# A change to a kernel

A Trainium2 kernel in raw Bass. Each change is traced through the code before it is run; then its result is given, and at the end why.

## The inputs

From the reference program:

~~~python
kernel_name = 'mk_decoder_postln_d1_seqx_r4_4f60dd'
~~~

The reference program's inputs, by name, type and shape:

~~~text
x: float32 [4, 512, 256]
ctx_1024: float32 [4, 512, 256]
L0_attn_q_w: float32 [256, 256]
L0_attn_k_w: float32 [256, 256]
L0_attn_v_w: float32 [256, 256]
L0_attn_b_w: float32 [4, 256]
L0_attn_convq_w: float32 [256, 4]
L0_attn_convk_w: float32 [256, 4]
L0_attn_convv_w: float32 [256, 4]
L0_attn_fir_s: float32 [4, 64, 3]
L0_attn_fir_l: float32 [4, 64, 31]
L0_attn_fir_wd: float32 [4, 64, 64]
L0_attn_g1_w: float32 [512, 316]
L0_attn_g1_b: float32 [512]
L0_attn_g2_w: float32 [20, 512]
L0_attn_g2_b: float32 [20]
L0_attn_value_bias: float32 [4]
L0_attn_log_temp: float32 [4]
L0_attn_floor_logit: float32 [4]
L0_attn_onorm_w: float32 [64]
L0_attn_o_w: float32 [256, 256]
L0_xattn_Wq: float32 [256, 256]
L0_xattn_bq: float32 [256]
L0_xattn_Wk: float32 [256, 256]
L0_xattn_bk: float32 [256]
L0_xattn_Wv: float32 [256, 256]
L0_xattn_bv: float32 [256]
L0_xattn_Wo: float32 [256, 256]
L0_xattn_bo: float32 [256]
L0_ffn_w_gate: int32 [768, 256]
L0_ffn_w_up: int32 [768, 256]
L0_ffn_w_down: int32 [256, 768]
~~~

## The kernel

This version passes the check below. Parts that the changes do not touch are left out, as marked.

~~~python
from contextlib import ExitStack
import numpy as np
import concourse.bass as bass
from concourse import mybir
F32 = mybir.dt.float32
I32 = mybir.dt.int32
ALU = mybir.AluOpType
ACT = mybir.ActivationFunctionType
AX = mybir.AxisListType
P = 128
B, L, D = 4, 512, 256
H, DK = 4, 64
KT = D // P
TT = L // P
BT = B * TT
NJ = L // DK
CONV_K, FIR_S, FIR_L, FIR_W = 4, 3, 31, 64
LEVELS = 7
GH = 2 * D
NG = 5
HID = 768
MF = HID // P
XH, XD = 16, 16
TOPK = 6
PIECE = 8
NPIECE = D // PIECE
PER_BATCH = NPIECE // B
TOEP_BUFS = 4
HALF = L // 2
BIG = 3.0e38
# ... lines 31 to 67 left out
LATE_CONST = ("dft", "idft")
class Signal:
    def __init__(self, sem, per_round, base=0):
        self.sem, self.n, self.base = sem, per_round, base
    def at(self, rnd, k):
        return rnd * self.n + (self.base + k)
def carve(arena, sizes, at=0):
# ... lines 75 to 88 left out
def over_last(ap, n):
    return ap.unsqueeze(len(ap.shape)).broadcast_to(list(ap.shape) + [n])
def over_tiles(ap, n):
    return ap.unsqueeze(1).broadcast_to([ap.shape[0], n] + list(ap.shape[1:]))
def layer_norm(dve, scratch, b, x, buf, sig, summed, dst, done):
# ... lines 94 to 107 left out
def layer(nc, dr, out):
    ctx = ExitStack()
    with ctx:
        def sb(name, shape, dt=F32):
            return ctx.enter_context(nc.sbuf_tensor(name, shape, dt))
        def signals(stage, names, from_one):
            return {n: Signal(ctx.enter_context(nc.semaphore(f"{n}_{stage}")), k, int(n in from_one))
                    for n, k in names.items()}
        bank = [ctx.enter_context(nc.psum_tensor(f"bank{i}", [P, 512], F32)) for i in range(8)]
# ... lines 117 to 122 left out
        const = {n: sb("c_" + n, [P, w]) for n, w in const_shapes.items()}
# ... lines 124 to 150 left out
        first_loaded = Signal(ctx.enter_context(nc.semaphore("first_loaded")), 0)
        late_loaded = Signal(ctx.enter_context(nc.semaphore("late_loaded")), 0)
        loaded = Signal(ctx.enter_context(nc.semaphore("loaded")), 0)
        ready = Signal(ctx.enter_context(nc.semaphore("ready")), 0)
# ... lines 155 to 161 left out
        def tap_one(nc, acc, src, m, j):
            return nc.vector.scalar_tensor_tensor(out=acc[:, j:L], in0=src[:, 0:L - j],
                                                  scalar=conv_w[:, m, CONV_K - 1 - j:CONV_K - j], in1=acc[:, j:L],
                                                  op0=ALU.mult, op1=ALU.add)
        with nc.Block() as block:
# ... lines 167 to 170 left out
                def load_xT(b):
                    sp.dma_start(A1["xT"], dr["xT"][b].rearrange("(k p) t -> p k t", p=P)).then_inc(s1["xT_in"].sem, 16)
                def load(dst, src):
                    sp.dma_start(dst, src).then_inc(loaded.sem, 16)
                    n_loads[0] += 1
# ... lines 176 to 202 left out
            def _(pe):
                def project(b):
                    pe.wait_ge(s1["xT_in"].sem, s1["xT_in"].at(b, 16))
                    for m in range(KT):
                        for k in range(KT):
                            i = nc.tensor.matmul(bank[m][:], qkv_w[:, k, (m + 4) * P:(m + 5) * P], A1["xT"][:, k, :],
                                                 start=(k == 0), stop=(k == KT - 1))
                        i.then_inc(s1["proj"].sem, 1)
                def turn(b, more):
                    pe.wait_ge(s1["silu"].sem, s1["silu"].at(b, 2))
                    for w in range(4):
                        pe.wait_ge(s1["v_out"].sem, s1["v_out"].at(b, w - 3) if w == 3 else s1["v_out"].at(b, 0))
                        for j in range(2):
                            for k in range(KT):
# ... lines 217 to 220 left out
                    if more:
                        pe.wait_ge(s1["conv"].sem, s1["conv"].at(b, 6))
                        project(b + 1)
                    pe.wait_ge(s1["sh_conv"].sem, s1["sh_conv"].at(b, 6))
# ... lines 225 to 238 left out
            def _(act):
                a = nc.scalar.activation
                act.wait_ge(first_loaded.sem, 16 * 4)
                with act.Fori(0, B) as b:
                    for m in range(KT):
                        act.wait_ge(s1["proj"].sem, s1["proj"].at(b, m + 1))
                        a(A1["acc"][:, m, :], bank[m][:], ACT.Copy, scale=conv_w[:, m + 4, CONV_K - 1:CONV_K])\
                            .then_inc(s1["tap_last"].sem, 1)
                    for m in range(KT):
                        act.wait_ge(s1["conv"].sem, s1["conv"].at(b, 3 * m + 3))
                        a(A1["vT"][:, m, DK:], A1["acc"][:, m, :], ACT.Silu).then_inc(s1["silu"].sem, 1)
                    for w in range(4):
                        act.wait_ge(s1["v_turned"].sem, s1["v_turned"].at(b, w + 1))
# ... lines 252 to 261 left out
            def _(dve):
# ... lines 263 to 266 left out
                with dve.Fori(0, B) as b:
                    for m in range(KT):
                        for j in range(1, CONV_K):
                            if j == 1:
                                dve.wait_ge(s1["tap_last"].sem, s1["tap_last"].at(b, m + 1))
                            else:
                                dve.wait_ge(s1["conv"].sem, s1["conv"].at(b, 3 * m + j - 1))
                            tap_one(nc, A1["acc"][:, m, :], bank[m], m + 4, j).then_inc(s1["conv"].sem, 1)
                    dve.wait_ge(s1["silu"].sem, s1["silu"].at(b, 2))
                    for k in range(KT):
                        for j in range(FIR_S):
# ... lines 278 to 295 left out
            def _(pool):
                g = nc.gpsimd
                g.memset(A1["vT"][:, 0, 0:DK], 0.0).then_inc(s1["pads"].sem, 1)
                g.memset(A1["vT"][:, 1, 0:DK], 0.0).then_inc(s1["pads"].sem, 1)
                g.memset(half_exp[:, 0, :], -0.5).then_inc(s1["pads"].sem, 1)
                g.memset(half_exp[:, 1, :], 0.5).then_inc(s1["pads"].sem, 1)
        WL = B * NJ * D
        wl = arena[:, 0:WL].rearrange("p (j c) -> p j c", c=D)
        TOEP = 2 * DK * PIECE
        toep = [arena[:, WL + i * TOEP:WL + (i + 1) * TOEP].rearrange("p (f c) -> p f c", c=PIECE) for i in range(TOEP_BUFS)]
        A2 = carve(arena, {
            "xT": (KT, L), "acc": (4, L), "qT": (KT, L), "kT": (KT, L), "k_tok": (TT, D), "v_sc": (TT, D),
            "AL": (TT, H, P), "ALT": (TT, H, P), "atT": (TT, H, P), "X": (TT, H, P), "Z": (TT, H, P // 2), "U": (D,),
            "S": (2, KT, P), "ss": (32,), "rn": (2, TT, H), "rec": (16,), "th": (16,), "C": (TT, H)},
            at=WL + TOEP_BUFS * TOEP)
        A2["XT"] = A2["AL"]
        A2["sq"] = A2["ALT"].rearrange("p t h c -> p t (h c)")
        k_sq = A2["ALT"].rearrange("p t h c -> p (t h c)")[:, 0:TT * D]
        free_2 = ("o_out",)
        s2 = signals(2, {
            "xT_in": 16, "proj": 4, "tap_last": 4, "conv": 12, "silu": 4, "squares": 2, "beta_mm": 1, "ssq_mm": 1, "k_sums": 2,
            "k_turned": 2, "k_out": 2, "beta_th": 1, "ss_eps": 2, "norms": 1, "c_steps": 3, "gram": 4, "a_scaled": 16,
            "attn_mm": 8, "attn_out": 8, "v_scaled": 1, "x_first": 8, "a_turned": 4, "at_out": 4, "z_mm": 12,
            "z_out": 12, "w_mm": 12, "x_out": 12, "x_turned": 28, "xt_out": 24, "xt_last": 4, "ks_mm": 3, "r_out": 3,
            "u_mm": 4, "u_out": 4, "s_mm": 3, "s_out": 3, "o_mm": 4, "o_out": 4, "fir_mm": PER_BATCH,
            "fir_out": PER_BATCH}, free_2)
        toep_in = [Signal(ctx.enter_context(nc.semaphore(f"toep_in{i}")), 32 * PER_BATCH // TOEP_BUFS)
                   for i in range(TOEP_BUFS)]
        TURN_BANKS = (6, 7)
        turn_bank = lambda i: bank[TURN_BANKS[i % 2]]
        pair_half = lambda first, t: bank[first + t // 2][:, (t % 2) * D:(t % 2 + 1) * D]
        ATTN_STEPS = 2 * TT
        def evens(ap, k):
            return ap.rearrange("p h (g two s) -> p (h g) two s", two=2, s=1 << k)[:, :, 0, :]
        with nc.Block() as block:
            @block.sync
            def _(sp):
                for n in free_2:
                    sp.sem_inc(s2[n].sem, 1)
                def load_xT(b):
                    sp.dma_start(A2["xT"], dr["xT"][b].rearrange("(k p) t -> p k t", p=P)).then_inc(s2["xT_in"].sem, 16)
                def load_toep(i, piece):
                    for f in range(2):
                        src = dr[("toep_w", "toep_l")[f]][piece]
                        src = bass.AP(src.tensor, src.offset, [[PIECE, P], [1, DK * PIECE]])
                        sp.dma_start(toep[i][:, f * DK:(f + 1) * DK, :].rearrange("p f c -> p (f c)"), src)\
                            .then_inc(toep_in[i].sem, 16)
                def round_(b, more):
                    if more:
                        sp.wait_ge(s2["beta_mm"].sem, s2["beta_mm"].at(b, 1))
                        load_xT(b + 1)
                    for n in range(PER_BATCH):
                        if more or n + TOEP_BUFS < PER_BATCH:
                            sp.wait_ge(s2["fir_mm"].sem, s2["fir_mm"].at(b, n + 1))
                            load_toep(n % TOEP_BUFS, b * PER_BATCH + (n + TOEP_BUFS))
# ... lines 351 to 353 left out
                with sp.Fori(0, B - 1) as b:
                    round_(b, True)
                round_(B - 1, False)
            @block.tensor
            def _(pe):
                mm = nc.tensor.matmul
                def project(b, m, dst):
                    if m == 0:
                        pe.wait_ge(s2["xT_in"].sem, s2["xT_in"].at(b, 16))
                    for k in range(KT):
                        i = mm(dst[:], qkv_w[:, k, m * P:(m + 1) * P], A2["xT"][:, k, :],
                               start=(k == 0), stop=(k == KT - 1))
                    i.then_inc(s2["proj"].sem, 1)
                def side_step(b, n, more):
                    if n == 0:
                        pe.wait_ge(s2["ss_eps"].sem, s2["ss_eps"].at(b, 2))
                    elif n <= ATTN_STEPS:
                        pe.wait_ge(s2["attn_out"].sem, s2["attn_out"].at(b, n))
                    elif more:
                        pe.wait_ge(s2["conv"].sem, s2["conv"].at(b + 1, 3 * (n - ATTN_STEPS)))
                    if n < ATTN_STEPS:
                        t, e = n // 2, n % 2
                        r = DK * e
                        for k in range(KT):
                            i = mm(bank[2][:, k * P:(k + 1) * P], A2["kT"][r:r + DK, k, t * P:(t + 1) * P],
                                   A2["qT"][r:r + DK, k, t * P:(t + 1) * P], start=True, stop=True)
                        i.then_inc(s2["attn_mm"].sem, 1)
                    elif more:
                        project(b + 1, n - ATTN_STEPS, bank[2])
                def beta(b):
                    for t in range(TT):
                        for k in range(KT):
                            i = mm(bank[2][:, t * H:(t + 1) * H], A2["xT"][:, k, t * P:(t + 1) * P], beta_w[:, k, :],
                                   start=(k == 0), stop=(k == KT - 1))
                    i.then_inc(s2["beta_mm"].sem, 1)
                def filter_piece(b, n):
                    pe.wait_ge(toep_in[n % TOEP_BUFS].sem, toep_in[n % TOEP_BUFS].at(b, 32 * (n // TOEP_BUFS + 1)))
                    if n:
                        pe.wait_ge(s2["fir_out"].sem, s2["fir_out"].at(b, n))
                    for c in range(PIECE):
                        i = mm(bank[3][:, c * B * NJ:(c + 1) * B * NJ], toep[n % TOEP_BUFS][:, :, c],
                               v_win[:, :, b * (PER_BATCH * PIECE) + (n * PIECE + c)], start=True, stop=True)
                    i.then_inc(s2["fir_mm"].sem, 1)
                def turn_free(b, i):
                    i -= 2
                    if i < 0:
                        pe.wait_ge(s2["a_scaled"].sem, s2["a_scaled"].at(b, H * TT))
                        return
                    if i < TT:
                        pe.wait_ge(s2["at_out"].sem, s2["at_out"].at(b, i + 1))
                    elif i < TT + 24:
                        pe.wait_ge(s2["xt_out"].sem, s2["xt_out"].at(b, i + 1 - TT))
                    else:
                        pe.wait_ge(s2["xt_last"].sem, s2["xt_last"].at(b, i + 1 - TT - 24))
                def turn_x(b, k, t):
                    n = TT * k + t
                    if k == 0:
                        pe.wait_ge(s2["x_first"].sem, s2["x_first"].at(b, 2 * t + 2))
                    else:
                        pe.wait_ge(s2["x_out"].sem, s2["x_out"].at(b, n // 2 - 1))
                    turn_free(b, TT + n)
                    for h in range(H):
                        i = nc.tensor.transpose(turn_bank(TT + n)[:, h * P:(h + 1) * P], A2["X"][:, t, h, :], ident[:])
                    i.then_inc(s2["x_turned"].sem, 1)
                def round_(b, more):
                    filter_piece(b, 0)
                    pe.wait_ge(s2["silu"].sem, s2["silu"].at(b, 2))
                    pe.wait_ge(s2["o_out"].sem, s2["o_out"].at(b, 0))
                    for i2 in range(2):
                        for t in range(2):
                            for k in range(KT):
                                i = nc.tensor.transpose(bank[4 + i2][:, t * D + k * P:t * D + (k + 1) * P],
                                                        A2["kT"][:, k, (2 * i2 + t) * P:(2 * i2 + t + 1) * P], ident[:])
                        i.then_inc(s2["k_turned"].sem, 1)
                    pe.wait_ge(s2["k_out"].sem, s2["k_out"].at(b, 2))
                    for t in range(TT):
                        if t >= 2:
                            pe.wait_ge(s2["a_scaled"].sem, s2["a_scaled"].at(b, H * (t - 1)))
                        for h in range(H):
                            r, k = DK * (h % 2), h // 2
                            kk = A2["kT"][r:r + DK, k, t * P:(t + 1) * P]
                            i = mm(bank[4 + 2 * (t % 2) + h % 2][:, k * P:(k + 1) * P], kk, kk, start=True, stop=True)
                        i.then_inc(s2["gram"].sem, 1)
                    pe.wait_ge(s2["squares"].sem, s2["squares"].at(b, 2))
                    pe.wait_ge(s2["beta_th"].sem, s2["beta_th"].at(b, 1))
                    for m in range(KT):
                        for t in range(TT):
                            c = 16 + t * H + 2 * m
                            i = mm(bank[2][:, c:c + 2], A2["sq"][:, m + 2, t * P:(t + 1) * P], const["heads"][:],
                                   start=True, stop=True)
                    i.then_inc(s2["ssq_mm"].sem, 1)
                    for t in range(TT):
                        pe.wait_ge(s2["a_scaled"].sem, s2["a_scaled"].at(b, H * (t + 1)))
                        turn_free(b, t)
                        for h in range(H):
                            i = nc.tensor.transpose(turn_bank(t)[:, h * P:(h + 1) * P], A2["AL"][:, t, h, :], ident[:])
                        i.then_inc(s2["a_turned"].sem, 1)
                    filter_piece(b, 1)
                    for k in range(1, LEVELS):
                        for t in range(TT):
                            n = TT * (k - 1) + t
                            if k == 1:
                                pe.wait_ge(s2["x_first"].sem, s2["x_first"].at(b, 2 * t + 2))
                                pe.wait_ge(s2["at_out"].sem, s2["at_out"].at(b, t + 1))
                            else:
                                pe.wait_ge(s2["x_out"].sem, s2["x_out"].at(b, n // 2 - 1))
                            for h in range(H):
                                i = mm(pair_half(0, t)[:, h * DK:(h + 1) * DK], A2["ALT"][:, t, h, :],
                                       A2["X"][:, t, h, :].rearrange("p (g two s) -> p g two s", two=2, s=1 << k)[:, :, 0, :],
                                       start=True, stop=True)
                            if t % 2:
                                i.then_inc(s2["z_mm"].sem, 1)
                                turn_x(b, k - 1, t - 1)
                                turn_x(b, k - 1, t)
                                side_step(b, 2 * (k - 1) + t // 2, more)
                        for t in range(TT):
                            n = TT * (k - 1) + t
                            pe.wait_ge(s2["z_out"].sem, s2["z_out"].at(b, n // 2 + 1))
                            pe.wait_ge(s2["xt_out"].sem, s2["xt_out"].at(b, n + 1))
                            for h in range(H):
                                i = mm(pair_half(4, t)[:, h * DK:(h + 1) * DK], A2["XT"][:, t, h, :], A2["Z"][:, t, h, :],
                                       start=True, stop=True)
                            if t % 2:
                                i.then_inc(s2["w_mm"].sem, 1)
                        filter_piece(b, 1 + k)
                    for t in range(TT):
                        turn_x(b, LEVELS - 1, t)
                    for t in range(TT):
                        tok = slice(t * P, (t + 1) * P)
                        if t:
                            pe.wait_ge(s2["s_out"].sem, s2["s_out"].at(b, t))
                            if t == 1:
                                if more:
                                    pe.wait_ge(s2["conv"].sem, s2["conv"].at(b + 1, 12))
                                else:
                                    pe.wait_ge(s2["attn_out"].sem, s2["attn_out"].at(b, 2 * TT))
                            for p in range(KT):
                                i = mm(bank[2][:, p * P:(p + 1) * P], A2["kT"][:, p, tok], A2["S"][:, t % 2, p, :],
                                       start=True, stop=True)
                            i.then_inc(s2["ks_mm"].sem, 1)
                            pe.wait_ge(s2["r_out"].sem, s2["r_out"].at(b, t))
                            pe.wait_ge(s2["u_out"].sem, s2["u_out"].at(b, t))
                        else:
                            pe.wait_ge(s2["v_scaled"].sem, s2["v_scaled"].at(b, 1))
                            pe.wait_ge(s2["x_out"].sem, s2["x_out"].at(b, 12))
                        pe.wait_ge(s2["xt_last"].sem, s2["xt_last"].at(b, t + 1))
                        rhs = A2["v_sc"][:, t, :]
                        for h in range(H):
                            i = mm(bank[4][:, h * DK:(h + 1) * DK], A2["XT"][:, t, h, :], rhs[:, h * DK:(h + 1) * DK],
                                   start=True, stop=True)
                        i.then_inc(s2["u_mm"].sem, 1)
                        pe.wait_ge(s2["u_out"].sem, s2["u_out"].at(b, t + 1))
                        if t < TT - 1:
                            for p in range(KT):
                                i = mm(bank[5][:, p * P:(p + 1) * P], A2["k_tok"][:, t, p * P:(p + 1) * P],
                                       A2["U"][:, p * P:(p + 1) * P], start=(t == 0 and p == 0),
                                       stop=(t == TT - 2 and p == KT - 1), skip_group_check=True)
                            i.then_inc(s2["s_mm"].sem, 1)
                        if t == 0:
                            pe.wait_ge(s2["attn_out"].sem, s2["attn_out"].at(b, 2 * TT))
                        if t >= 2:
                            pe.wait_ge(s2["o_out"].sem, s2["o_out"].at(b, t - 1))
                        else:
                            pe.wait_ge(s2["xt_last"].sem, s2["xt_last"].at(b, TT))
                        if t:
                            for p in range(KT):
                                mm(bank[6 + t % 2][:, p * P:(p + 1) * P], A2["qT"][:, p, tok], A2["S"][:, t % 2, p, :],
                                   start=(p == 0), stop=False, skip_group_check=True)
                        for h in range(H):
                            i = mm(bank[6 + t % 2][:, h * DK:(h + 1) * DK], A2["atT"][:, t, h, :],
                                   A2["U"][:, h * DK:(h + 1) * DK], start=(t == 0 and h == 0), stop=(h == H - 1),
                                   skip_group_check=True)
                        i.then_inc(s2["o_mm"].sem, 1)
                    pe.wait_ge(s2["fir_out"].sem, s2["fir_out"].at(b, PER_BATCH))
                    if more:
                        beta(b + 1)
                for m in range(4):
                    if m >= 2:
                        pe.wait_ge(s2["conv"].sem, s2["conv"].at(0, 3 * (m - 1)))
                    project(0, m, bank[m % 2])
                beta(0)
                with pe.Fori(0, B - 1) as b:
                    round_(b, True)
                round_(B - 1, False)
            @block.scalar
            def _(act):
                a = nc.scalar.activation
                def tap_last(b, m, src):
                    act.wait_ge(s2["proj"].sem, s2["proj"].at(b, m + 1))
                    a(A2["acc"][:, m, :], src[:], ACT.Copy, scale=conv_w[:, m, CONV_K - 1:CONV_K])\
                        .then_inc(s2["tap_last"].sem, 1)
                def filter_out(b, n):
                    act.wait_ge(s2["fir_mm"].sem, s2["fir_mm"].at(b, n + 1))
                    nc.scalar.copy(wl[:, :, bass.ds(b * (PER_BATCH * PIECE) + n * PIECE, PIECE)],
                                   bank[3][:, 0:D].rearrange("p (c j) -> p j c", c=PIECE)).then_inc(s2["fir_out"].sem, 1)
                def beta_tanh(b):
                    act.wait_ge(s2["beta_mm"].sem, s2["beta_mm"].at(b, 1))
                    a(A2["th"], bank[2][:, 0:16], ACT.Tanh, scale=0.5).then_inc(s2["beta_th"].sem, 1)
                def round_(b, more):
                    act.wait_ge(s2["o_out"].sem, s2["o_out"].at(b, 0))
                    for m in range(4):
                        if m == 2:
                            for i2 in range(2):
                                act.wait_ge(s2["k_turned"].sem, s2["k_turned"].at(b, i2 + 1))
                                nc.scalar.copy(A2["k_tok"][:, 2 * i2:2 * i2 + 2, :],
                                               bank[4 + i2][:].rearrange("p (t c) -> p t c", t=2))\
                                    .then_inc(s2["k_out"].sem, 1)
                        act.wait_ge(s2["conv"].sem, s2["conv"].at(b, 3 * m + 3))
                        a([A2["kT"], A2["qT"]][m // 2][:, m % 2, :], A2["acc"][:, m, :], ACT.Silu)\
                            .then_inc(s2["silu"].sem, 1)
                    for m in range(KT):
                        act.wait_ge(s2["silu"].sem, s2["silu"].at(b, m + 3))
                        a(A2["sq"][:, m + 2, :], A2["qT"][:, m, :], ACT.Square).then_inc(s2["squares"].sem, 1)
                    filter_out(b, 0)
                    for t in range(TT):
                        act.wait_ge(s2["a_turned"].sem, s2["a_turned"].at(b, t + 1))
                        nc.scalar.copy(A2["ALT"][:, t, :, :], turn_bank(t)[:].rearrange("p (h c) -> p h c", h=H))\
                            .then_inc(s2["at_out"].sem, 1)
                    for n in range(TT * (LEVELS - 1)):
                        if n % TT == 0:
                            filter_out(b, n // TT + 1)
                        act.wait_ge(s2["x_turned"].sem, s2["x_turned"].at(b, n + 1))
                        nc.scalar.copy(A2["XT"][:, n % TT, :, :], turn_bank(TT + n)[:].rearrange("p (h c) -> p h c", h=H))\
                            .then_inc(s2["xt_out"].sem, 1)
                        if more and n % 2 and n // 2 >= ATTN_STEPS:
                            tap_last(b + 1, n // 2 - ATTN_STEPS, bank[2])
                    filter_out(b, PER_BATCH - 1)
                    for t in range(TT):
                        act.wait_ge(s2["u_mm"].sem, s2["u_mm"].at(b, t + 1))
                        nc.scalar.copy(A2["U"], bank[4][:, 0:D]).then_inc(s2["u_out"].sem, 1)
                    if more:
                        beta_tanh(b + 1)
                for m in range(4):
                    tap_last(0, m, bank[m % 2])
                beta_tanh(0)
                with act.Fori(0, B - 1) as b:
                    round_(b, True)
                round_(B - 1, False)
            @block.vector
            def _(dve):
                v = nc.vector
                def conv(b, m, src):
                    for j in range(1, CONV_K):
                        if j == 1:
                            dve.wait_ge(s2["tap_last"].sem, s2["tap_last"].at(b, m + 1))
                        else:
                            dve.wait_ge(s2["conv"].sem, s2["conv"].at(b, 3 * m + j - 1))
                        tap_one(nc, A2["acc"][:, m, :], src, m, j).then_inc(s2["conv"].sem, 1)
                def round_(b, more):
                    dve.wait_ge(s2["beta_th"].sem, s2["beta_th"].at(b, 1))
# ... lines 604 to 610 left out
                    dve.wait_ge(s2["k_sums"].sem, s2["k_sums"].at(b, 2))
                    v.tensor_scalar(A2["ss"][:, 16:32], A2["ss"][:, 16:32], 1e-6, None, ALU.add).then_inc(s2["ss_eps"].sem, 1)
                    dve.wait_ge(s2["ss_eps"].sem, s2["ss_eps"].at(b, 1))
                    v.reciprocal(A2["rec"], A2["ss"][:, 16:32]).then_inc(s2["c_steps"].sem, 1)
                    dve.wait_ge(s2["c_steps"].sem, s2["c_steps"].at(b, 2))
                    v.tensor_tensor(A2["C"].rearrange("p t h -> p (t h)"), A2["rec"], A2["th"],
                                    ALU.mult).then_inc(s2["c_steps"].sem, 1)
                    dve.wait_ge(s2["c_steps"].sem, s2["c_steps"].at(b, 3))
                    for t in range(TT):
                        dve.wait_ge(s2["gram"].sem, s2["gram"].at(b, t + 1))
                        for h in range(H):
                            v.scalar_tensor_tensor(out=A2["AL"][:, t, h, :],
                                                   in0=bank[4 + 2 * (t % 2) + h % 2][:, (h // 2) * P:(h // 2 + 1) * P],
                                                   scalar=A2["C"][:, t, h:h + 1], in1=const["mask_lower"][:],
                                                   op0=ALU.mult, op1=ALU.mult).then_inc(s2["a_scaled"].sem, 1)
                        dve.wait_ge(s2["a_scaled"].sem, s2["a_scaled"].at(b, H * (t + 1)))
                        v.tensor_tensor(A2["X"][:, t, :, :], A2["AL"][:, t, :, :], over_tiles(const["level0"][:], H),
                                        ALU.mult).then_inc(s2["x_first"].sem, 1)
                        dve.wait_ge(s2["x_first"].sem, s2["x_first"].at(b, 2 * t + 1))
                        v.tensor_tensor(A2["X"][:, t, :, :], A2["X"][:, t, :, :], over_tiles(ident[:], H),
                                        ALU.add).then_inc(s2["x_first"].sem, 1)
                    dve.wait_ge(s2["ssq_mm"].sem, s2["ssq_mm"].at(b, 1))
                    v.tensor_scalar(A2["ss"][:, 0:16], bank[2][:, 16:32], 1e-6, None, ALU.add).then_inc(s2["ss_eps"].sem, 1)
                    def side_step(n):
                        if n < ATTN_STEPS:
                            t, e = n // 2, n % 2
                            dve.wait_ge(s2["attn_mm"].sem, s2["attn_mm"].at(b, n + 1))
                            v.tensor_tensor(A2["atT"][:, t, e::2, :], bank[2][:, 0:D].rearrange("p (h c) -> p h c", h=2),
                                            over_tiles(const["mask_upper"][:], 2), ALU.mult).then_inc(s2["attn_out"].sem, 1)
                        elif more:
                            conv(b + 1, n - ATTN_STEPS, bank[2])
                    for k in range(1, LEVELS):
                        for i in range(2):
                            dve.wait_ge(s2["z_mm"].sem, s2["z_mm"].at(b, 2 * k - 1 + i))
                            v.tensor_tensor(A2["Z"][:, 2 * i:2 * i + 2, :, :].rearrange("p t h c -> p (t h) c"),
                                            bank[i][:].rearrange("p (g c) -> p g c", c=DK),
                                            over_tiles(levels[:, k - 1, :], 2 * H), ALU.mult).then_inc(s2["z_out"].sem, 1)
                            if k > 1 or i:
                                side_step(2 * (k - 1) + i - 1)
                        for i in range(2):
                            dve.wait_ge(s2["w_mm"].sem, s2["w_mm"].at(b, 2 * k - 1 + i))
                            x = evens(A2["X"][:, 2 * i:2 * i + 2, :, :].rearrange("p t h c -> p (t h) c"), k)
                            v.tensor_tensor(x, x, bank[4 + i][:].rearrange("p (g s) -> p g s", s=1 << k),
                                            ALU.subtract).then_inc(s2["x_out"].sem, 1)
                    side_step(2 * (LEVELS - 1) - 1)
                    for t in range(TT):
                        dve.wait_ge(s2["x_turned"].sem, s2["x_turned"].at(b, TT * (LEVELS - 1) + t + 1))
                        v.tensor_tensor(A2["XT"][:, t, :, :], turn_bank(TT * LEVELS + t)[:].rearrange("p (h c) -> p h c", h=H),
                                        over_last(A2["C"][:, t, :], P), ALU.mult).then_inc(s2["xt_last"].sem, 1)
                    for t in range(TT):
                        if t:
                            dve.wait_ge(s2["ks_mm"].sem, s2["ks_mm"].at(b, t))
                            v.tensor_tensor(A2["v_sc"][:, t, :], A2["v_sc"][:, t, :], bank[2][:, 0:D],
                                            ALU.subtract).then_inc(s2["r_out"].sem, 1)
                        if t < TT - 1:
                            dve.wait_ge(s2["s_mm"].sem, s2["s_mm"].at(b, t + 1))
                            v.tensor_tensor(A2["S"][:, (t + 1) % 2, :, :], bank[5][:, 0:D].rearrange("p (k c) -> p k c", k=KT),
                                            over_tiles(const["blocks"][:], KT), ALU.mult).then_inc(s2["s_out"].sem, 1)
                        if t == 0:
                            dve.wait_ge(s2["norms"].sem, s2["norms"].at(b, 1))
# ... lines 671 to 674 left out
                for m in range(4):
                    conv(0, m, bank[m % 2])
                with dve.Fori(0, B - 1) as b:
                    round_(b, True)
                round_(B - 1, False)
            @block.gpsimd
            def _(pool):
                g = nc.gpsimd
                with pool.Fori(0, B) as b:
                    pool.wait_ge(s2["ss_eps"].sem, s2["ss_eps"].at(b, 2))
                    g.tensor_tensor(A2["rn"].rearrange("p a t h -> p (a t h)"), A2["ss"],
                                    half_exp[:, :, :].rearrange("p a n -> p (a n)"), ALU.pow).then_inc(s2["norms"].sem, 1)
                    pool.wait_ge(s2["norms"].sem, s2["norms"].at(b, 1))
                    g.tensor_tensor(A2["v_sc"].rearrange("p t (h c) -> p t h c", h=H),
                                    v_tiles[:, bass.ds(b * TT, TT), 1, :].rearrange("p t (h c) -> p t h c", h=H),
                                    over_last(A2["rn"][:, 1, :, :], DK), ALU.mult).then_inc(s2["v_scaled"].sem, 1)
        A3 = carve(arena, {
            "xT": (KT, L), "x": (TT, D), "st": (TT * 3, 3, H), "tw": (NJ, 3, H), "sw": (NJ, 24), "statT": (L,),
# ... lines 693 to 702 left out
        def branch(n, b):
            if n == 0:
                src = wl[:, bass.ds(b * NJ, NJ), :]
            elif n == 3:
                src = v_tiles[:, bass.ds(b * TT, TT), 1, :]
            else:
                src = [short, delta][n - 1][:, bass.ds(b * TT, TT), :]
            return src.rearrange("p t (h c) -> p t h c", h=H)
        def stat(n, s):
            if n == 0:
                return A3["tw"][:, :, s, :]
            return A3["st"].rearrange("p (t r) s h -> p t r s h", r=3)[:, :, n - 1, s, :]
        with nc.Block() as block:
# ... lines 716 to 730 left out
            def _(pe):
                mm = nc.tensor.matmul
                pe.wait_ge(s3["zeros3"].sem, 2)
                with pe.Fori(0, B) as b:
# ... lines 735 to 748 left out
                    for m in range(GH // P):
# ... lines 750 to 754 left out
                        mm(bank[2 + m % 2][:], g1s_w[0:88, m * P:(m + 1) * P], A3["statT"][0:88, :],
                           start=False, stop=True).then_inc(s3["hdn_mm"].sem, 1)
                    pe.wait_ge(s3["gelu"].sem, s3["gelu"].at(b, GH // P))
                    pe.wait_ge(s3["lg_steps"].sem, s3["lg_steps"].at(b, 0))
# ... lines 759 to 792 left out
            def _(act):
                a = nc.scalar.activation
                act.wait_ge(s3["zeros3"].sem, 2)
                with act.Fori(0, B) as b:
                    for n in range(4):
                        act.wait_ge(s3["sq_used"].sem, s3["sq_used"].at(b, n - 1 if n >= 2 else 0))
                        T = NJ if n == 0 else TT
                        a(A3["sqb"][:, n % 2, 0:T * D].rearrange("p (t h c) -> p t h c", t=T, h=H), branch(n, b),
# ... lines 801 to 821 left out
            def _(dve):
                v = nc.vector
                dve.wait_ge(s3["zeros3"].sem, 2)
                with dve.Fori(0, B) as b:
                    for n in range(4):
                        T = NJ if n == 0 else TT
                        v.tensor_reduce(stat(n, 0), branch(n, b), AX.X, ALU.add).then_inc(s3["red"].sem, 1)
                        v.tensor_reduce(stat(n, 2), branch(n, b), AX.X, ALU.max,
                                        apply_absolute_value=True).then_inc(s3["red"].sem, 1)
                        dve.wait_ge(s3["sq_out"].sem, s3["sq_out"].at(b, n + 1))
                        v.tensor_reduce(stat(n, 1), A3["sqb"][:, n % 2, 0:T * D].rearrange("p (t h c) -> p t h c", t=T, h=H),
# ... lines 833 to 849 left out
                    v.tensor_tensor(flat(lg), bank[4][:, 0:80].rearrange("p (t n) -> p t n", t=TT),
                                    over_tiles(g2_bias[:], TT), ALU.add).then_inc(s3["lg_steps"].sem, 1)
                    dve.wait_ge(s3["lg_steps"].sem, s3["lg_steps"].at(b, 1))
                    v.tensor_tensor(flat(lg), flat(lg), over_tiles(inv_temp5[:, :, :].rearrange("p h g -> p (h g)"), TT),
# ... lines 854 to 862 left out
                    dve.wait_ge(s3["lg_steps"].sem, s3["lg_steps"].at(b, 6))
                    v.tensor_tensor(A3["mx"], A3["mx"], over_tiles(keep[:], TT), ALU.mult).then_inc(s3["lg_steps"].sem, 1)
                    dve.wait_ge(s3["lg_steps"].sem, s3["lg_steps"].at(b, 7))
                    v.tensor_tensor(groups(w), groups(lg), over_last(mx, NG), ALU.mult).then_inc(s3["lg_steps"].sem, 1)
# ... lines 867 to 937 left out
        with nc.Block() as block:
            @block.sync
            def _(sp):
                for n in free_4:
                    sp.sem_inc(s4[n].sem, 1)
                with sp.Fori(0, B) as b:
                    sp.wait_ge(s4["ceo"].sem, s4["ceo"].at(b, 0))
                    sp.dma_start(A4["ctx"], dr["ctx"][b].rearrange("(t p) d -> p t d", p=P)).then_inc(s4["ctx_in"].sem, 16)
# ... lines 946 to 1045 left out
            def spectra(i):
                return {"qr": A4["QF"][:, 0::2, :], "qi": A4["QF"][:, 1::2, :],
                        "kr": A4["KVF"][:, 0::2, 0:D], "ki": A4["KVF"][:, 1::2, 0:D],
                        "vr": A4["KVF"][:, 0::2, D:2 * D], "vi": A4["KVF"][:, 1::2, D:2 * D]}[i]
            @block.vector
            def _(dve):
                v = nc.vector
                dve.wait_ge(s4["sentinels"].sem, 2)
                with dve.Fori(0, B) as b:
# ... lines 1055 to 1072 left out
                    for n, (o, x, y, op) in enumerate(steps):
                        if n >= 3:
                            dve.wait_ge(s4["cc"].sem, s4["cc"].at(b, n if n == 5 else n - 1))
                        v.tensor_tensor(o, x, y, op).then_inc(s4["cc"].sem, 1)
                    dve.wait_ge(s4["corr_mm"].sem, s4["corr_mm"].at(b, 1))
# ... lines 1078 to 1166 left out
        with nc.Block() as block:
            @block.sync
            def _(sp):
                for n in free_5:
                    sp.sem_inc(s5[n].sem, 1)
                wi = A5["wi"].bitcast(I32)
                for n, (name, k) in enumerate((("w_gateT", KT), ("w_upT", KT), ("w_downT", MF))):
                    sp.dma_start(wi[:, n, :].rearrange("p (k n) -> p k n", k=k),
                                 dr[name].rearrange("(k p) n -> p k n", p=P)).then_inc(s5["w_in"].sem, 16)
                with sp.Fori(0, B) as b:
                    sp.wait_ge(s5["y_out"].sem, s5["y_out"].at(b, 4))
                    sp.dma_start(out[b].rearrange("(t p) d -> p t d", p=P), A5["y"]).then_inc(s5["stored"].sem, 16)
                sp.wait_ge(s5["stored"].sem, s5["stored"].at(B, 0))
            @block.tensor
            def _(pe):
                mm = nc.tensor.matmul
                pe.wait_ge(s5["w_f32"].sem, 3)
                with pe.Fori(0, B) as b:
# ... lines 1185 to 1190 left out
                    for m in range(MF):
                        for w, first, done in (("wg", 2, "gate_mm"), ("wu", 4, "up_mm")):
                            pe.wait_ge(s5["h_out"].sem, s5["h_out"].at(b, m - 1 if m >= 2 else 0))
                            for k in range(KT):
                                i = mm(bank[first + m % 2][:], A5[w][:, k, m * P:(m + 1) * P], A5["x2T"][:, k, :],
# ... lines 1196 to 1206 left out
            def _(act):
# ... lines 1208 to 1212 left out
                with act.Fori(0, B) as b:
# ... lines 1214 to 1216 left out
                    for m in range(MF):
                        act.wait_ge(s5["gate_mm"].sem, s5["gate_mm"].at(b, m + 1))
                        act.wait_ge(s5["h_out"].sem, s5["h_out"].at(b, m - 1 if m >= 2 else 0))
                        nc.scalar.activation(A5["sg"][:, m % 2, :], bank[2 + m % 2][:], ACT.Silu)\
                            .then_inc(s5["gate_silu"].sem, 1)
# ... lines 1222 to 1237 left out
            def _(pool):
                with pool.Fori(0, B) as b:
                    pool.wait_ge(s5["res5"].sem, s5["res5"].at(b, 0))
                    nc.gpsimd.tensor_copy(A5["x2"], short[:, bass.ds(b * TT, TT), :]).then_inc(s5["x2_copy"].sem, 1)
                    pool.wait_ge(s5["ln_st"].sem, s5["ln_st"].at(b, 9))
                    nc.gpsimd.tensor_tensor(A5["rs"], A5["ve"], half_exp[:, 0, 0:TT], ALU.pow).then_inc(s5["ln_rs"].sem, 1)
def kernel(**inputs):
    import concourse.bacc as _bacc
    from concourse.bass_utils import run_bass_kernel_spmd as _run
    def turned(name):
        return np.ascontiguousarray(np.asarray(inputs[name]).T)
# ... lines 1249 to 1252 left out
    def hankel(name):
        w = a[name].reshape(D, -1)
        z = np.zeros((P - 1 + DK, D), w.dtype)
        z[P - w.shape[1]:P] = w.T
        return np.ascontiguousarray(z.reshape(-1, NPIECE, PIECE).transpose(1, 0, 2))
# ... lines 1258 to 1277 left out
    dr = {n: nc.dram_tensor("in_" + n, v.shape, mybir.dt.from_np(v.dtype), kind="ExternalInput").ap()
          for n, v in arrays.items()}
    out = nc.dram_tensor("out_0", (B, L, D), F32, kind="ExternalOutput").ap()
# ... lines 1281 to 1284 left out
~~~

## The check

Each version is built for the chip and then run in the instruction-level simulator with its race detector on. The run must end, and the outputs must be finite and agree with the reference within bounds. A version can fail by a data race, a semaphore race, a deadlock, NaN or inf, wrong values, a read of memory that it has not written, or a refusal by the build. The simulator fills memory that was never written with NaN and refuses most reads of bytes that still belong to an earlier tile. The race detector takes semaphore waits and drains, with what follows from them, as order. Queue order serves between TensorE's matmuls and transposes, except in the row-tile case below; on another engine it does not order a compute instruction's write after an earlier compute instruction's read, whatever the distance. It also counts as data races, when nothing orders them, two engines on one PSUM bank and 32-partition quadrant, reads included; two matmuls from different row tiles of one tiling mode into one bank and quadrant; and two Pool instructions in which different Q7 cores both read or both write the same 16 partitions, the cores being counted from each operand's start partition. A wait on an engine's compute instruction covers its earlier compute instructions. Most reads of SBUF or PSUM bytes last written under another tensor's name are refused, padding included.

## Change 1, to the kernel above

~~~diff
--- before.py
+++ after.py
@@ -315,7 +315,7 @@
         s2 = signals(2, {
             "xT_in": 16, "proj": 4, "tap_last": 4, "conv": 12, "silu": 4, "squares": 2, "beta_mm": 1, "ssq_mm": 1, "k_sums": 2,
             "k_turned": 2, "k_out": 2, "beta_th": 1, "ss_eps": 2, "norms": 1, "c_steps": 3, "gram": 4, "a_scaled": 16,
-            "attn_mm": 8, "attn_out": 8, "v_scaled": 1, "x_first": 8, "a_turned": 4, "at_out": 4, "z_mm": 12,
+            "attn_mm": 4, "attn_out": 8, "v_scaled": 1, "x_first": 8, "a_turned": 4, "at_out": 4, "z_mm": 12,
             "z_out": 12, "w_mm": 12, "x_out": 12, "x_turned": 28, "xt_out": 24, "xt_last": 4, "ks_mm": 3, "r_out": 3,
             "u_mm": 4, "u_out": 4, "s_mm": 3, "s_out": 3, "o_mm": 4, "o_out": 4, "fir_mm": PER_BATCH,
             "fir_out": PER_BATCH}, free_2)
@@ -324,7 +324,7 @@
         TURN_BANKS = (6, 7)
         turn_bank = lambda i: bank[TURN_BANKS[i % 2]]
         pair_half = lambda first, t: bank[first + t // 2][:, (t % 2) * D:(t % 2 + 1) * D]
-        ATTN_STEPS = 2 * TT
+        SIDE = {1: 0, 2: 1, 3: 2, 4: 3}
         def evens(ap, k):
             return ap.rearrange("p h (g two s) -> p (h g) two s", two=2, s=1 << k)[:, :, 0, :]
         with nc.Block() as block:
@@ -364,22 +364,6 @@
                         i = mm(dst[:], qkv_w[:, k, m * P:(m + 1) * P], A2["xT"][:, k, :],
                                start=(k == 0), stop=(k == KT - 1))
                     i.then_inc(s2["proj"].sem, 1)
-                def side_step(b, n, more):
-                    if n == 0:
-                        pe.wait_ge(s2["ss_eps"].sem, s2["ss_eps"].at(b, 2))
-                    elif n <= ATTN_STEPS:
-                        pe.wait_ge(s2["attn_out"].sem, s2["attn_out"].at(b, n))
-                    elif more:
-                        pe.wait_ge(s2["conv"].sem, s2["conv"].at(b + 1, 3 * (n - ATTN_STEPS)))
-                    if n < ATTN_STEPS:
-                        t, e = n // 2, n % 2
-                        r = DK * e
-                        for k in range(KT):
-                            i = mm(bank[2][:, k * P:(k + 1) * P], A2["kT"][r:r + DK, k, t * P:(t + 1) * P],
-                                   A2["qT"][r:r + DK, k, t * P:(t + 1) * P], start=True, stop=True)
-                        i.then_inc(s2["attn_mm"].sem, 1)
-                    elif more:
-                        project(b + 1, n - ATTN_STEPS, bank[2])
                 def beta(b):
                     for t in range(TT):
                         for k in range(KT):
@@ -434,6 +418,15 @@
                             kk = A2["kT"][r:r + DK, k, t * P:(t + 1) * P]
                             i = mm(bank[4 + 2 * (t % 2) + h % 2][:, k * P:(k + 1) * P], kk, kk, start=True, stop=True)
                         i.then_inc(s2["gram"].sem, 1)
+                        if t:
+                            pe.wait_ge(s2["attn_out"].sem, s2["attn_out"].at(b, 2 * t))
+                        else:
+                            pe.wait_ge(s2["silu"].sem, s2["silu"].at(b, 4))
+                        for h in range(H):
+                            r, k = DK * (h % 2), h // 2
+                            i = mm(bank[h % 2][:, k * P:(k + 1) * P], A2["kT"][r:r + DK, k, t * P:(t + 1) * P],
+                                   A2["qT"][r:r + DK, k, t * P:(t + 1) * P], start=True, stop=True)
+                        i.then_inc(s2["attn_mm"].sem, 1)
                     pe.wait_ge(s2["squares"].sem, s2["squares"].at(b, 2))
                     pe.wait_ge(s2["beta_th"].sem, s2["beta_th"].at(b, 1))
                     for m in range(KT):
@@ -453,6 +446,7 @@
                         for t in range(TT):
                             n = TT * (k - 1) + t
                             if k == 1:
+                                pe.wait_ge(s2["attn_out"].sem, s2["attn_out"].at(b, 2 * TT))
                                 pe.wait_ge(s2["x_first"].sem, s2["x_first"].at(b, 2 * t + 2))
                                 pe.wait_ge(s2["at_out"].sem, s2["at_out"].at(b, t + 1))
                             else:
@@ -465,7 +459,12 @@
                                 i.then_inc(s2["z_mm"].sem, 1)
                                 turn_x(b, k - 1, t - 1)
                                 turn_x(b, k - 1, t)
-                                side_step(b, 2 * (k - 1) + t // 2, more)
+                        if more and k in SIDE:
+                            if SIDE[k] == 0:
+                                pe.wait_ge(s2["ss_eps"].sem, s2["ss_eps"].at(b, 2))
+                            else:
+                                pe.wait_ge(s2["conv"].sem, s2["conv"].at(b + 1, 3 * SIDE[k]))
+                            project(b + 1, SIDE[k], bank[2])
                         for t in range(TT):
                             n = TT * (k - 1) + t
                             pe.wait_ge(s2["z_out"].sem, s2["z_out"].at(b, n // 2 + 1))
@@ -486,7 +485,7 @@
                                 if more:
                                     pe.wait_ge(s2["conv"].sem, s2["conv"].at(b + 1, 12))
                                 else:
-                                    pe.wait_ge(s2["attn_out"].sem, s2["attn_out"].at(b, 2 * TT))
+                                    pe.wait_ge(s2["ss_eps"].sem, s2["ss_eps"].at(b, 2))
                             for p in range(KT):
                                 i = mm(bank[2][:, p * P:(p + 1) * P], A2["kT"][:, p, tok], A2["S"][:, t % 2, p, :],
                                        start=True, stop=True)
@@ -509,8 +508,6 @@
                                        A2["U"][:, p * P:(p + 1) * P], start=(t == 0 and p == 0),
                                        stop=(t == TT - 2 and p == KT - 1), skip_group_check=True)
                             i.then_inc(s2["s_mm"].sem, 1)
-                        if t == 0:
-                            pe.wait_ge(s2["attn_out"].sem, s2["attn_out"].at(b, 2 * TT))
                         if t >= 2:
                             pe.wait_ge(s2["o_out"].sem, s2["o_out"].at(b, t - 1))
                         else:
@@ -575,8 +572,8 @@
                         act.wait_ge(s2["x_turned"].sem, s2["x_turned"].at(b, n + 1))
                         nc.scalar.copy(A2["XT"][:, n % TT, :, :], turn_bank(TT + n)[:].rearrange("p (h c) -> p h c", h=H))\
                             .then_inc(s2["xt_out"].sem, 1)
-                        if more and n % 2 and n // 2 >= ATTN_STEPS:
-                            tap_last(b + 1, n // 2 - ATTN_STEPS, bank[2])
+                        if more and n % TT == TT - 1 and n // TT + 1 in SIDE:
+                            tap_last(b + 1, SIDE[n // TT + 1], bank[2])
                     filter_out(b, PER_BATCH - 1)
                     for t in range(TT):
                         act.wait_ge(s2["u_mm"].sem, s2["u_mm"].at(b, t + 1))
@@ -623,6 +620,10 @@
                                                    in0=bank[4 + 2 * (t % 2) + h % 2][:, (h // 2) * P:(h // 2 + 1) * P],
                                                    scalar=A2["C"][:, t, h:h + 1], in1=const["mask_lower"][:],
                                                    op0=ALU.mult, op1=ALU.mult).then_inc(s2["a_scaled"].sem, 1)
+                        dve.wait_ge(s2["attn_mm"].sem, s2["attn_mm"].at(b, t + 1))
+                        for e in range(2):
+                            v.tensor_tensor(A2["atT"][:, t, e::2, :], bank[e][:, 0:D].rearrange("p (h c) -> p h c", h=2),
+                                            over_tiles(const["mask_upper"][:], 2), ALU.mult).then_inc(s2["attn_out"].sem, 1)
                         dve.wait_ge(s2["a_scaled"].sem, s2["a_scaled"].at(b, H * (t + 1)))
                         v.tensor_tensor(A2["X"][:, t, :, :], A2["AL"][:, t, :, :], over_tiles(const["level0"][:], H),
                                         ALU.mult).then_inc(s2["x_first"].sem, 1)
@@ -631,28 +632,19 @@
                                         ALU.add).then_inc(s2["x_first"].sem, 1)
                     dve.wait_ge(s2["ssq_mm"].sem, s2["ssq_mm"].at(b, 1))
                     v.tensor_scalar(A2["ss"][:, 0:16], bank[2][:, 16:32], 1e-6, None, ALU.add).then_inc(s2["ss_eps"].sem, 1)
-                    def side_step(n):
-                        if n < ATTN_STEPS:
-                            t, e = n // 2, n % 2
-                            dve.wait_ge(s2["attn_mm"].sem, s2["attn_mm"].at(b, n + 1))
-                            v.tensor_tensor(A2["atT"][:, t, e::2, :], bank[2][:, 0:D].rearrange("p (h c) -> p h c", h=2),
-                                            over_tiles(const["mask_upper"][:], 2), ALU.mult).then_inc(s2["attn_out"].sem, 1)
-                        elif more:
-                            conv(b + 1, n - ATTN_STEPS, bank[2])
                     for k in range(1, LEVELS):
                         for i in range(2):
                             dve.wait_ge(s2["z_mm"].sem, s2["z_mm"].at(b, 2 * k - 1 + i))
                             v.tensor_tensor(A2["Z"][:, 2 * i:2 * i + 2, :, :].rearrange("p t h c -> p (t h) c"),
                                             bank[i][:].rearrange("p (g c) -> p g c", c=DK),
                                             over_tiles(levels[:, k - 1, :], 2 * H), ALU.mult).then_inc(s2["z_out"].sem, 1)
-                            if k > 1 or i:
-                                side_step(2 * (k - 1) + i - 1)
                         for i in range(2):
+                            if more and i == 1 and k - 1 in SIDE:
+                                conv(b + 1, SIDE[k - 1], bank[2])
                             dve.wait_ge(s2["w_mm"].sem, s2["w_mm"].at(b, 2 * k - 1 + i))
                             x = evens(A2["X"][:, 2 * i:2 * i + 2, :, :].rearrange("p t h c -> p (t h) c"), k)
                             v.tensor_tensor(x, x, bank[4 + i][:].rearrange("p (g s) -> p g s", s=1 << k),
                                             ALU.subtract).then_inc(s2["x_out"].sem, 1)
-                    side_step(2 * (LEVELS - 1) - 1)
                     for t in range(TT):
                         dve.wait_ge(s2["x_turned"].sem, s2["x_turned"].at(b, TT * (LEVELS - 1) + t + 1))
                         v.tensor_tensor(A2["XT"][:, t, :, :], turn_bank(TT * LEVELS + t)[:].rearrange("p (h c) -> p h c", h=H),
~~~

### Trace

**Step 1. The hunks in order.**
- `"attn_mm": 8` becomes 4 per round.
- `ATTN_STEPS` goes; `SIDE = {1: 0, 2: 1, 3: 2, 4: 3}` comes, mapping level to projection m.
- PE `side_step` is removed. It carried the waits on `ss_eps`, `attn_out` and `conv` around bank 2.
- PE gram loop: adds four q·k matmuls per t into banks 0 and 1, one `attn_mm` per t, with waits on `attn_out` or `silu`.
- PE level 1: adds a wait for `attn_out` 8 before Z matmuls write banks 0 and 1.
- PE levels 1 to 4: `project(b + 1, SIDE[k], bank[2])` between the Z loop and the W loop, with a wait on `ss_eps` or `conv`.
- PE state loop: at t == 1 without `more`, waits `ss_eps` 2; the t == 0 wait on `attn_out` is removed.
- ACT: `tap_last(b + 1, ...)` after the fourth XT copy of levels 1 to 4.
- DVE gram loop: two masked products into `atT` per t, from banks 0 and 1.
- DVE levels: `side_step` removed; `conv(b + 1, SIDE[k - 1], bank[2])` in the second loop when `i == 1`.

**Step 2. New attention matmuls: operands and row tiles.**
Head h uses rows `r = DK * (h % 2)` and `bank[h % 2]`, columns `k*P` with k = h//2. Heads 0 and 2 (rows 0–63) go to bank 0, heads 1 and 3 (rows 64–127) to bank 1. Could two row tiles meet in one bank? No: the bank index is the row-tile index.
Each matmul has `start=True`. The second in a bank clears bits, not data, as the Trainium skill's PSUM page says, and nothing accumulates there. DVE reads `bank[e][:, 0:D]` as two heads into `atT[:, t, e::2, :]`, that is heads e and e+2, which matches. Each DVE product has one PSUM input; the mask is in SBUF.

**Step 3. Banks 0 and 1 before the first attention write.**
In round 0 the prologue's projections m = 2, 3 sit there, read by ACT taps and DVE taps. The wait `s2["silu"].at(b, 4)` closes this: silu m waits `conv.at(b, 3 * m + 3)`, so silu 4 implies conv 12. In later rounds the last Z product was read under `z_out`, and PE waited for all 12 in its W loop.
For t = 1..3, `attn_out.at(b, 2 * t)` covers both DVE reads of the earlier t. For level 1, `attn_out.at(b, 8)` covers the last pair.

**Step 4. Does the gram loop block?**
PE at t = 0 waits silu 4. ACT needs k_turned 1 and 2, issued by PE earlier, and conv 12 from the prologue. DVE at t waits gram t+1, then attn_mm t+1; PE issues both before waiting for `attn_out` 2(t+1). With gram's `a_scaled.at(b, H * (t - 1))` this stays acyclic. DVE's lines 604–610 are left out; nothing is claimed of them.

**Step 5. Old readers of `atT`.**
The prior round's output matmuls read it. DVE's write now waits on `attn_mm`, which PE increments after those matmuls. The skill's TensorE page has matmuls completing in program order, so this closes.

**Step 6. Bank 2 and `acc` at level 1.**
`project(1, 0, bank[2])` waits `ss_eps` 2, so DVE has read columns 16:32. The beta columns were read before `beta_th`, waited on ahead of the ssq matmuls. `xT` is reloaded after `beta_mm`, and `project` with m == 0 waits `xT_in`.
ACT then writes `acc[:, 0, :]`, which its own silu read earlier. The queue does not order that write, but `proj` does: PE had waited for silu 4 before it.

**Step 7. The semaphore values into level 2, round 0 (`more` true).**
Prologue: four `conv(0, m)` calls of three increments, so conv = 12. No other instruction in stage 2 increments it.
Level 1, PE: Z (z_mm = 2), turns, project m = 0 (proj = 5), W (w_mm = 2).
Level 1, DVE: Z twice, then for i = 0 and 1 `w_mm.at(0, 1)` and `at(0, 2)`; x_out = 2. The conv test `k - 1 in SIDE` looks up 0, which is absent, so conv remains 12.
ACT: after n = 3, `tap_last(1, 0)`; tap_last = 5.

**Step 8. Level 2: where does conv for m = 0 run?**
PE, k = 2: the Z matmuls need x_out 1 and 2, both present; z_mm becomes 4. The turns bring x_turned to 8 as ACT and DVE serve them. PE then meets `pe.wait_ge(s2["conv"].sem, s2["conv"].at(b + 1, 3 * SIDE[k]))` with SIDE[2] = 1, so conv must reach 12·1 + 3 = 15. It stands at 12. The W loop of level 2 comes after this wait.
DVE, k = 2: both Z products are done. The second loop at i = 0 skips conv, since `i == 1` is false, and waits `w_mm.at(b, 2 * k - 1 + i)` = 3. w_mm stands at 2; its third increment is the level-2 W matmul for t = 1, behind PE's wait.
`conv(1, 0, bank[2])` sits at i = 1, after that wait in the same DVE stream.

**Step 9. Can another stream break the ring?**
ACT at n = 7 takes x_turned 8 and then runs `tap_last(1, 1)`, waiting proj 6, which PE has not issued. Pool only makes norms and scaled v. SP neither increments conv nor w_mm. So PE waits on DVE's conv and DVE waits on PE's w_mm, on every schedule.

**Step 10. The later places.**
For `more`, `conv.at(b + 1, 12)` guards bank 2 at t == 1; without it, `ss_eps` 2 covers its last reader. The removed t == 0 wait on `attn_out` is subsumed by level 1's wait for 8. Neither matters once level 2 stops.

**Step 11. Weighing.**
The accesses ahead of level 2 are ordered by the lines cited. The one certain fault is the ring in round 0, level 2: conv 15 against 12 on PE, w_mm 3 against 2 on DVE. The forecast is a deadlock.

Verdict before the run: it deadlocks (chance of passing: 2 in 100).

### Result

The version deadlocked.

~~~text
DeadlockException: Deadlock detected!
simulate(): machine quiescent with 16 timeline(s) still parked — deadlock:
  Core 0: PE waits for DVE, DVE waits for PE.
  The program has branches, so an instruction said to be still to come may never run.
  Core 0: PE is stuck at I-987 (Matmult, kernel.py:364): conv_2 (Sem118) is 12 and must be >= 15. DVE I-2989 (TensorScalarPtr, kernel.py:163) would add 1, but comes 2 instructions after I-2983, where DVE is stuck; 11 more instructions would add to it.
  Core 0: DVE is stuck at I-2983 (TensorTensor, kernel.py:646): w_mm_2 (Sem140) is 2 and must be >= 3. PE I-857 (Matmult, kernel.py:473) adds 1 on each pass of its loop, and PE is stuck in that loop at I-987; 23 more instructions would add to it.
  Core 0: SP is stuck at I-4657 (FusedRegOps, just before kernel.py:341): fir_mm_2 (Sem153) is 3 and must be >= 4. PE I-596 (Matmult, kernel.py:378) adds 1 on each pass of its loop, and PE is stuck in that loop at I-987; 15 more instructions would 
~~~

## Trying a fix

Step 8 found it: PE I-987 wants `conv_2` 15 at 12, DVE I-2983 wants `w_mm_2` 3 at 2. The cut SP line only trails. The `conv` call must precede the level's first `w_mm` wait; `i == 0` keeps PE's project placement.

~~~diff
--- before.py
+++ after.py
@@ -640,5 +640,5 @@
                                             over_tiles(levels[:, k - 1, :], 2 * H), ALU.mult).then_inc(s2["z_out"].sem, 1)
                         for i in range(2):
-                            if more and i == 1 and k - 1 in SIDE:
+                            if more and i == 0 and k - 1 in SIDE:
                                 conv(b + 1, SIDE[k - 1], bank[2])
                             dve.wait_ge(s2["w_mm"].sem, s2["w_mm"].at(b, 2 * k - 1 + i))
~~~

DVE now runs `conv(b + 1, SIDE[k - 1], bank[2])` before any `w_mm` wait of level k. Its `tap_last` needs only the projection that PE issued at level k - 1, so conv reaches 15, 18 and 21 for PE's waits, and 24 at level 5. The counts per round stay 12. The remaining risk is a hidden race around banks 0 and 1 or `atT`; the waits on `attn_out` and `attn_mm` appear to cover those. Chance of passing: 90 in 100.

The patched version passed the check.

The run confirms that the ring is gone and that counts and accesses pass the check; the patched version was not run on a chip. The patch cures the fault, since `conv` no longer stands behind a wait that needs it. It gives up letting the first `x_out` update of levels 2 to 5 precede those taps. Issuing PE's `project` after the W loop is another place to mend.

## Why change 1 failed

The rule comes from the code: each engine's stream is in order, so two waits deadlock when each needs an increment that stands behind the other. Before the change, all but the last `side_step` call of a DVE round ran in the Z loop, ahead of that level's `w_mm` waits. The last came after the levels, and its `conv` was first needed by PE's wait for `conv.at(b + 1, 12)`, which stands behind all the W matmuls. The Trainium skill's hang page lists unsatisfiable semaphore waits as a cause of hangs, so a chip would hang too.

The trace in hindsight. One sentence is false as worded, in step 7; the forecast does not rest on it. Step 8 decided it, and the message prints the counts that it named.

Step 7's "No other instruction in stage 2 increments it" is too broad: the looped round's `conv(b + 1, SIDE[k - 1], bank[2])` adds to it too, as step 8 says. The count of 12 at level 2 holds, since the message prints it; its one named adder and 11 more still to come make 12, the four three-tap calls for b + 1 in the looped round. Step 4 set aside lines 604–610; reaching level 2 shows that round 0's gram loop did not block. The patched version keeps the accesses that steps 2, 3, 5, 6 and 10 trace, and the check accepts them.

To carry over. When waits or increments are moved in the streams of several engines, list for each wait that this touches every earlier wait in the producer's stream, with values for each trip that differs, and check that none needs, directly or through another engine, an increment that the consumer issues after its own wait.
